# A change to a kernel

A Trainium2 kernel in raw Bass. Each change is traced through the code before it is run; then its result is given, and at the end why.

## The inputs

The reference program's inputs, by name, type and shape:

~~~text
dense_ctx: float32 [512, 16]
ids: int32 [512, 64]
tbl_0: float32 [1000, 16]
tbl_1: float32 [1250, 16]
tbl_2: float32 [125000, 16]
tbl_3: float32 [1000, 16]
tbl_4: float32 [12500, 16]
tbl_5: float32 [125000, 16]
tbl_6: float32 [1250, 16]
tbl_7: float32 [125000, 16]
tbl_8: float32 [125000, 16]
tbl_9: float32 [125000, 16]
tbl_10: float32 [12500, 16]
tbl_11: float32 [1000, 16]
tbl_12: float32 [125000, 16]
tbl_13: float32 [125000, 16]
tbl_14: float32 [125000, 16]
tbl_15: float32 [1000, 16]
tbl_16: float32 [12500, 16]
tbl_17: float32 [125000, 16]
tbl_18: float32 [1250, 16]
tbl_19: float32 [1250, 16]
tbl_20: float32 [1250, 16]
tbl_21: float32 [125000, 16]
tbl_22: float32 [1000, 16]
tbl_23: float32 [125000, 16]
tbl_24: float32 [125000, 16]
tbl_25: float32 [1250, 16]
tbl_26: float32 [125000, 16]
tbl_27: float32 [1250, 16]
tbl_28: float32 [1250, 16]
tbl_29: float32 [12500, 16]
tbl_30: float32 [12500, 16]
tbl_31: float32 [12500, 16]
tbl_32: float32 [12500, 16]
tbl_33: float32 [125000, 16]
tbl_34: float32 [12500, 16]
tbl_35: float32 [12500, 16]
tbl_36: float32 [1000, 16]
tbl_37: float32 [1250, 16]
tbl_38: float32 [1000, 16]
tbl_39: float32 [12500, 16]
tbl_40: float32 [1000, 16]
tbl_41: float32 [1250, 16]
tbl_42: float32 [1250, 16]
tbl_43: float32 [1000, 16]
tbl_44: float32 [1250, 16]
tbl_45: float32 [1250, 16]
tbl_46: float32 [12500, 16]
tbl_47: float32 [12500, 16]
tbl_48: float32 [1250, 16]
tbl_49: float32 [1000, 16]
tbl_50: float32 [1000, 16]
tbl_51: float32 [12500, 16]
tbl_52: float32 [12500, 16]
tbl_53: float32 [1000, 16]
tbl_54: float32 [1000, 16]
tbl_55: float32 [1000, 16]
tbl_56: float32 [1000, 16]
tbl_57: float32 [1250, 16]
tbl_58: float32 [1000, 16]
tbl_59: float32 [1000, 16]
tbl_60: float32 [1250, 16]
tbl_61: float32 [1250, 16]
tbl_62: float32 [1250, 16]
tbl_63: float32 [1250, 16]
W_top1: float32 [400, 512]
b_top1: float32 [512]
W_top2: float32 [512, 256]
b_top2: float32 [256]
W_top3: float32 [256, 1]
L0_rec_W0: float32 [128, 4096]
L0_rec_b0: float32 [128]
L0_rec_W1: float32 [128, 8192]
L0_rec_b1: float32 [128]
L0_rec_W2: float32 [128, 8192]
L0_rec_b2: float32 [128]
~~~

## The kernel

This version passes the check below. Parts that the changes do not touch are left out, as marked.

~~~python
from contextlib import ExitStack
import numpy as np
import concourse.bass as bass
from concourse import mybir
F32 = mybir.dt.float32
F32R = mybir.dt.float32r
I32 = mybir.dt.int32
ALU = mybir.AluOpType
ACT = mybir.ActivationFunctionType
AX = mybir.AxisListType
P = 128
BATCH, FIELDS, EMBED, HID, DENSE = 512, 64, 16, 128, 16
COLS = 512
CHUNK_B = COLS // EMBED
CHUNKS = BATCH // CHUNK_B
HALF_B = CHUNK_B // 2
SHIFTS = 8
PAIR_SHIFTS = 4
QUAD = 4
# ... lines 20 to 22 left out
TILE_B = HALF_ROWS // EMBED
HALVES, BANK_BLOCKS = 2, BLOCKS // 2
GRAM_BANKS = 2
X0_ROWS = 3 * FIELDS
X1_ROWS = HID + SHIFTS
L2_GROUPS = SHIFTS * SHIFTS // QUAD // QUAD
GROUPS = 1 + L2_GROUPS
ALL_GROUPS = CHUNKS * GROUPS
SPLIT_UNITS = 3
L1_SPLIT = 2 * QUAD
L2_SPLIT = L2_GROUPS * SPLIT_UNITS * QUAD
SPLIT_TILES = L1_SPLIT + L2_SPLIT
L1_PLAIN, L2_PLAIN = 2 * QUAD, L2_GROUPS * QUAD
# ... lines 36 to 41 stand in the diff
W2_PART = 16
F_BLOCK = 8
HALF_BLOCKS = FIELDS // F_BLOCK
GRAM_BLOCKS = 2 * HALF_BLOCKS
PLAIN_BLOCKS = W2_PART // F_BLOCK
# ... lines 47 to 52 stand in the diff
def is_plain(k):
    return k % HALF_BLOCKS < PLAIN_BLOCKS
def splits_before(k):
    return sum(not is_plain(n) for n in range(k))
class Chunk:
    def __init__(self, n, r):
        self.n, self.r = n, r
        self.par = r % 2
    def plus(self, k):
        return Chunk(self.n, self.r + k)
    def is_(self, number):
        return isinstance(self.n, int) and 2 * self.n + self.r == number
    def count(self, per_chunk, more=0):
        if isinstance(self.n, int):
            return per_chunk * (2 * self.n + self.r) + more
        return self.n * (2 * per_chunk) + (per_chunk * self.r + more)
    def turn(self, per_turn, more=0):
        if isinstance(self.n, int):
            return per_turn * (self.n + self.r // 2) + more
        return self.n * per_turn + (per_turn * (self.r // 2) + more)
class Group:
    def __init__(self, chunk, j, k=None):
        self.chunk, self.j, self.k = chunk, j, k
        self.is_first = chunk.is_(0) and j == -1
        self.has_layer1 = not chunk.is_(CHUNKS - 1)
        self.is_layer1 = self.layer1_at(0)
    def count(self, per_group, more=0):
        return self.chunk.count(GROUPS * per_group, per_group * (1 + self.j) + more)
    def layer1_at(self, back):
        j = self.j - back
        return j in (-1, 0) if self.chunk.is_(0) else self.has_layer1 and j == 2
    def before(self):
        if self.chunk.is_(0):
            return 1 + self.j, min(1 + self.j, 2)
        return 1 + self.j, 1 + (self.has_layer1 and self.j > 2)
    def units(self, more=0):
        groups, layer1 = self.before()
        return self.chunk.count(2 * GROUPS - 1, 2 * groups - layer1 + more)
    def unit_slot(self, pos):
        groups, layer1 = self.before()
        return (2 * groups - layer1 + pos // 3) % UNIT_SLOTS
    def float_slot(self, pos):
        groups, layer1 = self.before()
        return (groups + layer1 + pos // 3) % FLOAT_SLOTS
    def unit_freed(self, pos):
        past = [(0, 1)] if pos == 3 else []
        for back in range(1, 4):
            past += [(back, 1)] if self.layer1_at(back) else [(back, 3), (back, 1)]
        back, at = past[UNIT_SLOTS - 1]
        return self.freed(back, at)
    def float_freed(self, pos):
        past = [(0, 0)] if pos == 3 else []
        for back in range(1, 4):
            past += [(back, 3), (back, 0)] if self.layer1_at(back) else [(back, 0)]
        back, at = past[FLOAT_SLOTS - 1]
        return self.freed(back, at)
    def freed(self, back, at):
        if self.chunk.is_(0) and self.j - back < -1:
            return None
        return self.count(QUAD, at + 1 - QUAD * back)
    def copies(self, more=0):
        return self.chunk.count(COPIES, PAIR_SHIFTS + self.k + more)
# ... lines 115 to 121 stand in the diff
    if c.is_(1):
        return Group(c.plus(-1), 0, 0)
    return Group(c.plus(-1), 2, 4)
def layer2_group(c, i):
    if c.is_(0):
        return Group(c, i + 1, PAIR_SHIFTS + 2 * i)
# ... lines 128 to 134 stand in the diff
    with ExitStack() as ctx:
        def sb(name, shape, dt=F32):
            return ctx.enter_context(nc.sbuf_tensor(name, shape, dt))
        def ps(name, shape):
            return ctx.enter_context(nc.psum_tensor(name, shape, F32))
        def sem(name):
            return ctx.enter_context(nc.semaphore(name))
# ... lines 142 to 145 left out
        rows = sb("rows", [P, CHUNKS * HALF_B], I32)
        rows_chunk = sb("rows_chunk", [P, 2, HALF_B], I32)
# ... lines 148 to 152 left out
        w_hi = sb("w_hi", [P, SPLIT_TILES, HID], F32R)
        w_lo, w_whole = sb_twice("w_lo", "w_whole", [P, SPLIT_TILES, HID])
# ... lines 155 to 159 left out
        emb = sb("emb", [P, 2, HALF_B * EMBED])
        x0_shift = sb("x0_shift", [P, 2, SHIFTS, COLS])
        land = sb("land", [P, LAND_SLOTS, COLS])
# ... lines 163 to 165 left out
        z_sq = sb("z_sq", [FIELDS, COLS])
        x1 = sb("x1", [P, COLS])
        x2 = sb("x2", [P, COLS])
        x2t = sb("x2t", [P, COLS])
# ... lines 170 to 172 left out
        work = gram[:, :, :].rearrange("p f b -> p (f b)")
# ... lines 174 to 179 left out
        wt1_sb, wt1d_sb = x0_shift[:, 0, 0:3, :], x0_shift[0:DENSE, 0, 3, :]
        dense_sb = emb[0:DENSE, :, :].rearrange("p a n -> p (a n)")
        w2_first = x0_shift[:, 0, 4:8, :].rearrange("p k (t o) -> p (k t) o", o=HID)
        w2_parts = [w2_first] + [w_whole[:, k * W2_PART:(k + 1) * W2_PART, :] for k in range(3)]
        def gram_view(b):
            return b.rearrange("p q (h n) -> p (q h) n", h=CHUNKS // QUAD).rearrange("p c (f b) -> p c f b", f=F_BLOCK)
        gram_buffers = [gram_view(b) for b in (z_float[:, 0], z_float[:, 1], z[:, HALVES_SLOT], x0_shift[:, 1, 0:QUAD], x0_shift[:, 1, QUAD:])]
        GRAM_BUFFERS = len(gram_buffers)
        gram_hi, gram_lo = ([gram_view(b[:, slot]) for slot in range(UNIT_SLOTS)] for b in (z_hi, z_lo))
        GRAM_SLOTS = len(gram_hi)
        wt2_sb = land[:, 0:2, :].rearrange("p a (h n) -> p (a h) n", h=2)
        h1, h2, y_sb = z_float[:, 0], z_float[:, 1], z_sq[0:1, :]
        acc1 = ps("acc1", [P, COLS])
        acc2 = ps("acc2", [P, COLS])
        operand = [ps("operand_even", [P, COLS]), ps("operand_odd", [P, COLS])]
        z_ps = ps("z_ps", [P, 2, COLS])
        turn_gram_ps = ps("turn_gram_ps", [P, COLS])
# ... lines 197 to 205 stand in the diff
        w2_rounded, w2_split = sem("w2_rounded"), sem("w2_split")
        gram_rounded, gram_split = sem("gram_rounded"), sem("gram_split")
        w_rounded, w_split = sem("w_rounded"), sem("w_split")
        w0_staged = sem("w0_staged")
        rows_step, rows_ready, rows_free, rows_copied, gather_begun = (
            sem(s) for s in ("rows_step", "rows_ready", "rows_free", "rows_copied", "gather_begun"))
        w0_summed = sem("w0_summed")
        gathered = [sem("gathered_even"), sem("gathered_odd")]
        x0_stored = [sem("x0_stored_even"), sem("x0_stored_odd")]
        x0_loaded = [sem("x0_loaded_even"), sem("x0_loaded_odd")]
        x0_rest_loaded = [sem("x0_rest_loaded_even"), sem("x0_rest_loaded_odd")]
        x1_stored, gram_stored = sem("x1_stored"), sem("gram_stored")
        landed = [sem(f"landed_{s}") for s in range(LAND_SLOTS)]
        copied, squared = sem("copied"), sem("squared")
        formed = sem("formed")
        halves_formed = sem("halves_formed")
        rounded = sem("rounded")
        halves_rounded = sem("halves_rounded")
        subtracted = sem("subtracted")
        halves_split = sem("halves_split")
        used = sem("used")
        half_used = sem("half_used")
        x2_turned, x0_turned, gram_done = (sem(s) for s in ("x2_turned", "x0_turned", "gram_done"))
        x1_ready, x2_ready, x2t_ready, gram_staged = (sem(s) for s in ("x1_ready", "x2_ready", "x2t_ready", "gram_staged"))
        sum1_ready, sum2_ready, sum3_ready, block_ready = (sem(s) for s in ("sum1_ready", "sum2_ready", "sum3_ready", "block_ready"))
        bias3_ready = sem("bias3_ready")
        gram_loaded = [sem(f"gram_loaded_{s}") for s in range(GRAM_BUFFERS)]
        gram_used, sp_passed = sem("gram_used"), sem("sp_passed")
        top1_done, top2_done, top3_done = sem("top1_done"), sem("top2_done"), sem("top3_done")
        h1_ready, h2_ready, y_ready, y_stored = sem("h1_ready"), sem("h2_ready"), sem("y_ready"), sem("y_stored")
        block = ctx.enter_context(nc.Block())
        @block.sync
        def _(sp):
            def at(*offsets):
                return [x if isinstance(x, int) else sp.compute_val(x) for x in offsets]
            def wait_all(*waits):
                for s, value in [(s, at(value)[0]) for s, value in waits]:
                    sp.wait_ge(s, value)
                sp.sem_inc(sp_passed, 1)
# ... lines 245 to 253 stand in the diff
            sp.dma_start(w1_sb[:, :, :], w1).then_inc(w1_in, 16)
            def store_x0(c):
                offsets = at(*(c.count(X0_ROWS * COLS, s * (COLS // 2)) for s in range(2)))
                wait_all((gathered[c.par], c.turn(16 * HALF_B, 16 * HALF_B)))
                for s in range(2):
                    src = emb[s * FIELDS:(s + 1) * FIELDS, c.par, :].rearrange("p (r n) -> p r n", r=1)
                    dst = bass.AP(x0_scratch.tensor, offsets[s],
                                  [[COLS, FIELDS], [FIELDS * COLS, 3], [1, COLS // 2]])
                    sp.dma_start(dst, src.to_broadcast([FIELDS, 3, COLS // 2])).then_inc(x0_stored[c.par], 16)
            def load_copies(c, first, end, loaded, *waits):
                offset, = at(c.count(X0_ROWS * COLS, first * SHIFTS * COLS))
                wait_all(*waits)
                sp.dma_start(x0_shift[:, c.par, first:end], bass.AP(
# ... lines 267 to 278 stand in the diff
                else:
                    load_copies(c, 0, 1, x0_rest_loaded,
                                (x0_turned, c.count(1, -1)))
            def load_pair(c, m):
# ... lines 283 to 291 stand in the diff
                for half in range(2):
                    sp.dma_start(land[half * FIELDS:(half + 1) * FIELDS, slot, :], bass.AP(
                        x0_scratch.tensor, offsets[half], [[COLS, FIELDS], [1, COLS]])).then_inc(landed[slot], 16)
            def store_x1(c):
                offsets = at(c.count(X1_ROWS * COLS), c.count(X1_ROWS * COLS, HID * COLS))
                wait_all((x1_ready, c.count(1, 1)))
                for offset, n in zip(offsets, (HID, SHIFTS)):
                    sp.dma_start(bass.AP(x1_scratch.tensor, offset, [[COLS, n], [1, COLS]]),
                                 x1[0:n, :]).then_inc(x1_stored, 16)
# ... lines 301 to 307 stand in the diff
                sp.dma_start(land[:, g.land_slot(n), :], bass.AP(
                    x1_scratch.tensor, offset, [[COLS, P], [1, COLS]])).then_inc(landed[g.land_slot(n)], LANDED)
            def store_gram(c, half):
                offset, = at(c.count(2 * F_BLOCK * HALF_B, half * F_BLOCK * HALF_B))
                wait_all((gram_staged, c.count(BLOCKS, 2 * half + 2)))
                sp.dma_start(bass.AP(gram_scratch.tensor, offset,
                                     [[2 * CHUNKS * FIELDS * HALF_B, HID], [2 * CHUNKS * F_BLOCK * HALF_B, HALF_BLOCKS],
                                      [1, F_BLOCK * HALF_B]]),
                             gram[:, :, :].rearrange("p (k f) b -> p k (f b)", f=F_BLOCK)).then_inc(gram_stored, 16)
            def round_(c, near_end=False):
                prev, nxt = c.plus(-1), c.plus(1)
                load_x0(nxt)
                load_x0_rest(nxt)
                load_pair(nxt, 0)
                load_pair(nxt, 1)
                load_x0_base(nxt)
                if not c.is_(1):
                    store_gram(c.plus(-2), 1)
                load_pair(nxt, 2)
                load_pair(nxt, 3)
                for i in range(4, SHIFTS):
                    load_shift(c, i)
                store_gram(prev, 0)
                store_x1(nxt)
                for i in range(LAND_SLOTS):
                    load_shift(nxt, i)
                load_shift(nxt, 3)
                if not near_end:
# ... lines 336 to 356 stand in the diff
            for t, s in ((bt1_sb[:, :], bt1), (bt2_sb[:, :], bt2), (wt3_sb[:, :], wt3)):
                sp.dma_start(t, s).then_inc(top_in, 16)
            for i in range(5, SHIFTS):
                load_shift(c0, i)
            for i in range(4):
                load_shift(c1, i)
            store_x0(c0.plus(2))
            round_(c1)
# ... lines 365 to 368 left out
            round_(end.plus(-1), near_end=True)
            for par in range(2):
                sp.wait_ge(x0_stored[par], 16 * CHUNKS)
            sp.dma_start(dense_sb, dense).then_inc(top_in, 16)
            sp.wait_ge(halves_formed, Group(end.plus(-1), 4).count(2, 2))
            sp.wait_ge(x0_turned, CHUNKS - 1)
            sp.dma_start(wt1_sb, wt1).then_inc(top_in, 16)
            sp.dma_start(wt1d_sb, wt1d).then_inc(top_in, 16)
            sp.dma_start(w2_parts[0], w2[:, 0:W2_PART, :]).then_inc(w2_in[0], 16)
# ... lines 378 to 390 left out
            def load_w2(part, groups_used, units_used=0):
                sp.wait_ge(used, Group(end, groups_used).count(4, units_used))
                sp.dma_start(w2_parts[part], w2[:, part * W2_PART:(part + 1) * W2_PART, :]).then_inc(w2_in[part], 16)
# ... lines 394 to 401 left out
            sp.wait_ge(copied, CHUNKS * COPIES)
            sp.dma_start(wt2_sb, wt2).then_inc(wt2_in, 16)
            sp.wait_ge(gram_stored, 2 * 16 * (CHUNKS - 2))
            sp.wait_ge(used, QUAD * ALL_GROUPS)
# ... lines 406 to 425 left out
        def _(pool):
# ... lines 427 to 429 left out
            def gather(c, js):
                for j in js:
# ... lines 432 to 434 left out
                    ).then_inc(gathered[c.par], 16)
            def low_part(g, pos):
                slot = g.unit_slot(pos)
# ... lines 438 to 463 left out
        def _(dve):
            dve.wait_ge(ids_in, 32)
            for part, cols in enumerate((slice(0, 2 * HALF_B), slice(2 * HALF_B, CHUNKS * HALF_B))):
# ... lines 467 to 473 left out
                dve.tensor_scalar(rows[:, cols], ids_tmp[:, cols], info_sb[:, 2:3], None, ALU.add).then_inc(rows_ready, 1)
            w0_flat = w0_sb[:, :, :].rearrange("p t o -> p (t o)")
            for k in range(L1_PIECES):
                dve.wait_ge(w0_staged, k + 1)
                dve.tensor_tensor(stage[k], piece(w_whole, k), stage[k], ALU.add).then_inc(w0_summed, 1)
            for k, cols in enumerate(PLAIN_PIECES):
# ... lines 480 to 491 stand in the diff
                is_float = pos == 0 or pos == 3 and g.is_layer1
                freed = g.float_freed(pos) if is_float else g.unit_freed(pos)
                if freed is not None:
                    dve.wait_ge(used, freed)
                out = z_float[:, g.float_slot(pos)] if is_float else z[:, g.unit_slot(pos)]
                dve.tensor_tensor(out, *times(bank, QUAD, x0_tiles), ALU.mult).then_inc(formed, 1)
            def form_half(g, half, bank, x0_tiles):
                if not g.is_first or half:
                    dve.wait_ge(halves_split, g.count(2, half))
                dve.tensor_tensor(z_ps[:, :, :], *times(bank, 2, x0_tiles), ALU.mult).then_inc(halves_formed, 1)
            def split_half(g, half):
                dve.wait_ge(halves_rounded, g.count(2, half + 1))
                tiles = slice(2 * half, 2 * half + 2)
                dve.tensor_tensor(z_lo[:, HALVES_SLOT, tiles], z_ps[:, :, :],
                                  z_hi[:, HALVES_SLOT, tiles].bitcast(F32), ALU.subtract).then_inc(halves_split, 1)
            def layer1(c, pos, half=None):
# ... lines 508 to 515 stand in the diff
                    form_half(g, half, pair % 2, x0_shift[:, c.par, 1 + 2 * half:3 + 2 * half])
            def layer2(c, i, pos, half=None):
                g = layer2_group(c, i)
                if pos in (1, 2) and half != 1:
                    dve.wait_ge(copied, g.copies(pos // 2 + 1))
                if i == 0 and pos == 1:
                    dve.wait_ge(x0_rest_loaded[c.par], c.turn(32, 32))
                tile = QUAD * (pos % 2)
                if half is None:
                    form(g, pos, pos // 2, x0_shift[:, c.par, tile:tile + QUAD])
                else:
                    form_half(g, half, pos // 2, x0_shift[:, c.par, tile + 2 * half:tile + 2 * half + 2])
            def form_blocks(c):
                dve.wait_ge(x0_turned, c.count(1, 1))
                if not c.is_(0):
                    dve.wait_ge(gram_done, c.count(HALVES))
                shape = [P, BLOCKS, TILE_B, FIELDS]
                dve.tensor_tensor(
                    blocks[:, :, :, :],
                    x0t_ps[:, 0:BLOCKS, :].rearrange("p (k o) f -> p k o f", o=1).to_broadcast(shape),
# ... lines 536 to 555 left out
            def round_(c):
# ... lines 557 to 570 left out
                split_half(layer1_group(nxt), 1)
# ... lines 572 to 574 left out
                split_half(layer2_group(c, 2), 1)
                layer2(c, 3, 0)
                layer2_middle(c, 3)
                layer2(nxt, 0, 1)
                split_half(layer2_group(c, 3), 1)
# ... lines 580 to 585 stand in the diff
            dve.tensor_tensor(z_lo[:, g0.unit_slot(1)], z[:, g0.unit_slot(1)], z_hi[:, g0.unit_slot(1)].bitcast(F32),
# ... lines 587 to 592 stand in the diff
            split_half(layer1_group(c1), 1)
            sum1(c0)
            layer2(c0, 0, 1)
            layer2(c0, 0, 0)
            for i in range(L2_GROUPS):
                layer2_middle(c0, i)
                after = (c0, i + 1) if i < L2_GROUPS - 1 else (c1, 0)
                layer2(*after, 1)
                split_half(layer2_group(c0, i), 1)
                layer2(*after, 0)
            round_(c1)
# ... lines 604 to 607 left out
            round_(end.plus(-1))
            prev = end.plus(-1)
# ... lines 610 to 643 left out
        def _(act):
            def to_bank(g, n, bank, released=None):
                slot = g.land_slot(n)
                act.wait_ge(landed[slot], g.landed(n))
                if released is not None:
                    act.wait_ge(*released)
                act.activation(operand[bank][:, :], land[:, slot, :], ACT.Copy).then_inc(copied, 1)
            def released_by_layer2(g, bank):
                return (formed, g.count(3, 2)) if bank == 0 else (halves_formed, g.count(2, 2))
            def released_by_layer1(g, bank):
                return (halves_formed, g.count(2, 2)) if bank == 0 else (formed, g.count(3, 3))
            def take_rows(c):
                if c.is_(0) or c.is_(2):
                    act.wait_ge(rows_ready, 1 if c.is_(0) else 2)
                if not (c.is_(0) or c.is_(1)):
                    act.wait_ge(x0_stored[c.par], c.turn(32))
                    act.sem_inc(rows_free, 1)
                act.activation(rows_chunk[:, c.par, :], rows[:, bass.ds(c.count(HALF_B), HALF_B)], ACT.Copy).then_inc(rows_copied, 1)
            def round_unit(g, pos):
                act.wait_ge(formed, g.count(3, pos))
                act.activation(z_hi[:, g.unit_slot(pos)], z[:, g.unit_slot(pos)], ACT.Copy).then_inc(rounded, 1)
            def round_half(g, half):
                act.wait_ge(halves_formed, g.count(2, half + 1))
                if not g.is_first:
                    if half == 0:
                        act.wait_ge(half_used, g.count(1))
                    else:
                        act.wait_ge(used, g.count(4, -1))
                act.activation(z_hi[:, HALVES_SLOT, 2 * half:2 * half + 2], z_ps[:, :, :], ACT.Copy).then_inc(halves_rounded, 1)
# ... lines 673 to 679 stand in the diff
                    act.wait_ge(x1_stored, c.count(32))
                    act.wait_ge(sum1_ready, c.count(1))
                act.activation(x1[:, :], acc1[:, :], ACT.Identity, bias=bias_sb[:, 0:1]).then_inc(x1_ready, 1)
            def take_x2(c):
                act.wait_ge(used, layer2_group(c, 3).count(4, 4))
                if not c.is_(0):
                    act.wait_ge(sum2_ready, c.count(1))
                    act.wait_ge(x2_turned, c.count(1))
                act.activation(x2[:, :], acc2[:, :], ACT.Identity, bias=bias_sb[:, 1:2]).then_inc(x2_ready, 1)
            def take_x2t(c):
                act.wait_ge(x2_turned, c.count(1, 1))
                if not c.is_(0):
                    act.wait_ge(gram_done, c.count(HALVES))
                act.activation(x2t[:, :], turn_gram_ps[:, :], ACT.Copy).then_inc(x2t_ready, 1)
            def take_gram(c, half, bank):
                act.wait_ge(gram_done, c.count(HALVES, half + 1))
                if bank == 0 and not (c.is_(0) and half == 0):
                    act.wait_ge(gram_stored, c.count(32, 16 * half))
                act.activation(gram[:, :, :].rearrange("p f (k r b) -> p r k b f", k=BANK_BLOCKS, r=GRAM_BANKS)[:, bank],
                               gram_banks[bank].rearrange("p (k b f) -> p k b f", k=BANK_BLOCKS, f=FIELDS),
                               ACT.Copy).then_inc(gram_staged, 1)
            def round_(c, look_up=True):
# ... lines 702 to 738 left out
                to_bank(f, 0, 0, released_by_layer2(e, 0))
# ... lines 740 to 742 left out
                to_bank(f, 1, 1, released_by_layer2(e, 1))
                round_unit(f, 1)
                take_gram(prev, 1, 1)
            c0, c1 = Chunk(0, 0), Chunk(0, 1)
            g0, g1 = layer1_group(c0), layer1_group(c1)
            take_rows(c0)
            take_rows(c1)
            act.wait_ge(w0_in, 64)
            for k in range(L1_PIECES):
                act.activation(stage[k], w0b_split_flat[:, k * COLS:(k + 1) * COLS], ACT.Copy).then_inc(w0_staged, 1)
            for k, cols in enumerate(PLAIN_PIECES):
                act.activation(stage[L1_PIECES + k][:, 0:cols.stop - cols.start], w0b_stage[:, cols], ACT.Copy).then_inc(w0_staged, 1)
            for k in range(L1_PIECES):
# ... lines 756 to 788 stand in the diff
            round_unit(first, 1)
            for i in range(L2_GROUPS):
                g = layer2_group(c0, i)
                after = layer2_group(c0, i + 1) if i < L2_GROUPS - 1 else layer2_group(c1, 0)
                to_bank(after, 0, 0, released_by_layer2(g, 0))
                round_half(g, 0)
                round_unit(g, 3)
                if i == 0:
                    take_x1(c1)
                round_half(g, 1)
                to_bank(after, 1, 1, released_by_layer2(g, 1))
                round_unit(after, 1)
            round_(c1)
# ... lines 802 to 805 left out
            prev = end.plus(-1)
# ... lines 807 to 830 left out
            def round_w2(part):
                tiles = slice((part - 1) * W2_PART, part * W2_PART)
                act.wait_ge(w2_in[part], 16)
                act.activation(w_hi[:, tiles, :], w_whole[:, tiles, :], ACT.Copy).then_inc(w2_rounded, 1)
            def round_gram(k):
# ... lines 836 to 841 left out
                act.activation(gram_hi[n % GRAM_SLOTS], gram_buffers[k % GRAM_BUFFERS], ACT.Copy).then_inc(gram_rounded, 1)
# ... lines 843 to 856 left out
            act.activation(sums[:, 2, :], z_ps[:, 1, :], ACT.Identity, bias=bias3_sb[:, 0:1]).then_inc(sum3_ready, 1)
            act.wait_ge(top_in, 6 * 16)
            for m, bank in enumerate((acc1[:, :], operand[0][:, :], operand[1][:, :], z_ps[:, 0, :])):
                act.wait_ge(top1_done, m + 1)
                act.activation(h1[:, m, :], bank, ACT.Relu, bias=bt1_sb[:, m:m + 1]).then_inc(h1_ready, 1)
            for m, bank in enumerate((turn_gram_ps[:, :], x0t_ps[:, :, :].rearrange("p b f -> p (b f)"))):
                act.wait_ge(top2_done, m + 1)
                act.activation(h2[:, m, :], bank, ACT.Relu, bias=bt2_sb[:, m:m + 1]).then_inc(h2_ready, 1)
            act.wait_ge(top3_done, 1)
            act.activation(y_sb, acc2[0:1, :], ACT.Copy).then_inc(y_ready, 1)
        @block.tensor
        def _(pe):
            def float_unit(g, acc, weights, tile0, pos=0, start=False, stop=False):
                pe.wait_ge(formed, g.count(3, 2 if pos == 0 else 3))
                for q in range(QUAD):
                    mm = pe.matmul(acc[:, :], weights[:, tile0 + q, :], z_float[:, g.float_slot(pos), q, :],
                                   start=start and q == 0, stop=stop and q == QUAD - 1)
                mm.then_inc(used, 1)
            def split_tile(acc, tile, slot, q, stop):
                for n, (w, zz) in enumerate(((w_hi, z_hi), (w_hi, z_lo), (w_lo, z_hi))):
                    mm = pe.matmul(acc[:, :], w[:, tile, :], zz[:, slot, q, :], start=False, stop=stop and n == 2)
                return mm
            def split_unit(g, pos, acc, tile0, stop=False):
                pe.wait_ge(subtracted, g.units((pos + 1) // 2))
                for q in range(QUAD):
                    mm = split_tile(acc, tile0 + q, g.unit_slot(pos), q, stop and q == QUAD - 1)
                mm.then_inc(used, 1)
            def halves_unit(g, acc, tile0):
                for half, done in enumerate((half_used, used)):
                    pe.wait_ge(halves_split, g.count(2, half + 1))
                    for q in (2 * half, 2 * half + 1):
                        mm = split_tile(acc, tile0 + q, HALVES_SLOT, q, False)
                    mm.then_inc(done, 1)
            def layer1(c):
                g = layer1_group(c)
                pe.wait_ge(squared, c.count(1, 1))
# ... lines 893 to 925 left out
            def gram_of(c, half):
# ... lines 927 to 931 left out
                for k in range(BANK_BLOCKS):
                    b = half * BANK_BLOCKS + k
                    for r in range(GRAM_BANKS):
                        rows = slice(r * HALF_ROWS, (r + 1) * HALF_ROWS)
                        mm = pe.matmul(gram_banks[r][:, k * TILE_B * FIELDS:(k + 1) * TILE_B * FIELDS],
                                       x2t[rows, b * P:(b + 1) * P],
                                       blocks[rows, b].rearrange("p b f -> p (b f)"), start=True, stop=True)
                mm.then_inc(gram_done, 1)
            def round_(c, last=False):
                prev = c.plus(-1)
# ... lines 942 to 947 left out
                if not last:
                    layer1(c.plus(1))
                layer2(c, 2, (0,))
                gram_of(prev, 1)
                layer2(c, 2, (1, 2, 3))
# ... lines 953 to 964 stand in the diff
            turn_x0(c0)
            round_(c0.plus(1))
            with pe.Fori(0, (CHUNKS - 4) // 2) as n:
                round_(Chunk(n, 2))
                round_(Chunk(n, 3))
            end = Chunk(0, CHUNKS - 1)
            round_(end.plus(-1))
            round_(end, last=True)
            top_banks = (acc1[:, :], operand[0][:, :], operand[1][:, :], z_ps[:, 0, :])
# ... lines 974 to 980 left out
            def layer3(k):
                half, fb = k // HALF_BLOCKS, k % HALF_BLOCKS
                acc = z_ps[:, 1, half * half_b:(half + 1) * half_b]
                first, last = fb == 0, fb == HALF_BLOCKS - 1
                if is_plain(k):
                    pe.wait_ge(gram_loaded[k % GRAM_BUFFERS], 16 * (k // GRAM_BUFFERS + 1))
                    pe.wait_ge(w2_in[0], 16)
                    for f in range(F_BLOCK):
                        mm = pe.matmul(acc, w2_parts[0][:, fb * F_BLOCK + f, :], gram_buffers[k % GRAM_BUFFERS][:, :, f, :],
                                       start=first and f == 0, stop=False)
                else:
                    n = splits_before(k)
                    slot = n % GRAM_SLOTS
                    pe.wait_ge(gram_split, n + 1)
                    pe.wait_ge(w2_split, fb * F_BLOCK // W2_PART)
                    for f in range(F_BLOCK):
                        tile = (fb - PLAIN_BLOCKS) * F_BLOCK + f
                        for m, (w, g) in enumerate(((w_hi, gram_hi), (w_hi, gram_lo), (w_lo, gram_hi))):
                            mm = pe.matmul(acc, w[:, tile, :], g[slot][:, :, f, :], start=False,
                                           stop=last and f == F_BLOCK - 1 and m == 2)
                mm.then_inc(gram_used, 1)
# ... lines 1002 to 1020 left out
            for m, bank in enumerate((turn_gram_ps[:, :], x0t_ps[:, :, :].rearrange("p b f -> p (b f)"))):
                for k in range(TOP1 // P):
                    if m == 0:
                        pe.wait_ge(h1_ready, k + 1)
                    mm = pe.matmul(bank, wt2_sb[:, k, m * P:(m + 1) * P], h1[:, k, :],
                                   start=k == 0, stop=k == TOP1 // P - 1)
                mm.then_inc(top2_done, 1)
            for k in range(TOP2 // P):
                pe.wait_ge(h2_ready, k + 1)
                mm = pe.matmul(acc2[0:1, :], wt3_sb[:, k:k + 1], h2[:, k, :], start=k == 0, stop=k == TOP2 // P - 1)
            mm.then_inc(top3_done, 1)
# ... lines 1032 to 1037 stand in the diff
    g = (p + SHIFTS * k) % FIELDS
    return f.reshape(P, 16), g.reshape(P, 16)
def kernel(**inputs):
    import concourse.bacc as bacc
    from concourse.bass_utils import run_bass_kernel_spmd as run
    a = {k: np.asarray(v) for k, v in inputs.items()}
    table_list = [a[f"tbl_{f}"] for f in range(FIELDS)]
    sizes = np.array([t.shape[0] for t in table_list])
    first_row = np.concatenate([[0], np.cumsum(sizes)[:-1]])
    info = np.tile(np.stack([sizes, sizes - 1, first_row], axis=1), (2, 1)).astype(np.float32)
    ids = a["ids"].reshape(CHUNKS, 2, HALF_B, FIELDS).transpose(1, 3, 0, 2).reshape(P, CHUNKS * HALF_B)
    w0 = a["L0_rec_W0"]
    f, g = pair_fields()
    once = (f - g) % FIELDS == FIELDS // 2
    pairs = w0[:, f * FIELDS + g].transpose(1, 2, 0).reshape(P, 1, QUAD, QUAD * HID)
    pairs_turned = w0[:, g * FIELDS + f].transpose(1, 2, 0)
    pairs_turned[once] = 0
    pairs_turned = pairs_turned.reshape(P, 1, QUAD, QUAD * HID)
    squares = np.zeros((P, HID), np.float32)
# ... lines 1057 to 1063 stand in the diff
        "w0a_split": pairs[:, :, [0, 2]].reshape(P, L1_SPLIT, HID), "w0b_split": pairs_turned[:, :, [0, 2]].reshape(P, L1_SPLIT, HID),
        "w1": w1[:, :, 0].reshape(P, L2_PLAIN, HID), "w1_split": w1[:, :, 1:].reshape(P, L2_SPLIT, HID), "w2": w2,
        "bias": np.stack([a["L0_rec_b0"], a["L0_rec_b1"], a["L0_rec_b2"]], axis=1),
        "wt1": a["W_top1"][0:3 * HID].reshape(3, P, TOP1).transpose(1, 0, 2), "wt1d": a["W_top1"][3 * HID:],
        "bt1": a["b_top1"].reshape(TOP1 // P, P).T, "wt2": a["W_top2"].reshape(TOP1 // P, P, TOP2).transpose(1, 0, 2),
        "bt2": a["b_top2"].reshape(TOP2 // P, P).T, "wt3": a["W_top3"].reshape(TOP2 // P, P).T,
        "ident": np.eye(P, dtype=np.float32),
        "mask": (np.arange(P)[:, None] % HALF_ROWS // EMBED == np.arange(TILE_B)[None, :]).astype(np.float32),
    }
    arrays = {k: np.ascontiguousarray(v) for k, v in arrays.items()}
# ... lines 1074 to 1077 left out
    build(nc, out=out, **aps)
    got = run(nc, [{f"in_{k}": v for k, v in arrays.items()}], core_ids=[0])
    return got.results[0]["out_y"]
~~~

## The check

Each version is built for the chip and then run in the instruction-level simulator with its race detector on. The run must end, and the outputs must be finite and agree with the reference within bounds. A version can fail by a data race, a semaphore race, a deadlock, NaN or inf, wrong values, a read of memory that it has not written, or a refusal by the build. The simulator fills memory that was never written with NaN and refuses most reads of bytes that still belong to an earlier tile.

## Change 1, to the kernel above

~~~diff
--- before.py
+++ after.py
@@ -36,6 +36,10 @@
 FLOAT_SLOTS, UNIT_SLOTS = 2, 3
 HALVES_SLOT = UNIT_SLOTS
 L1_PAIR = {1: 0, 0: 1, 2: 2, 3: 3}
+FIRST_CHUNKS = 2
+FIRST_PAIRS = FIRST_CHUNKS * PAIR_SHIFTS
+PLACED = QUAD // 2
+TURN_COLS = P + SHIFTS * QUAD
 COPIES = PAIR_SHIFTS + SHIFTS
 LAND_SLOTS = 3
 LANDED = 2 * 16
@@ -47,6 +51,7 @@
 TOP1, TOP2 = 512, 256
 PIECE = COLS // HID
 L1_PIECES, SPLIT_PIECES = L1_SPLIT // PIECE, SPLIT_TILES // PIECE
+LATE_PIECES, STAGES = 3, 3
 PLAIN_PIECES = (slice(0, COLS), slice(COLS, 2 * COLS), slice(2 * COLS, (L1_PLAIN + 1) * HID))
 def piece(weights, k):
     return weights[:, k * PIECE:(k + 1) * PIECE, :].rearrange("p t o -> p (t o)")
@@ -115,7 +120,10 @@
     def land_slot(self, n):
         return (PAIR_SHIFTS + self.k + n) % LAND_SLOTS
     def landed(self, n):
-        return self.chunk.count(LANDED * COPIES // LAND_SLOTS, LANDED * ((PAIR_SHIFTS + self.k + n) // LAND_SLOTS + 1))
+        slot = self.land_slot(n)
+        not_loaded = sum(k % LAND_SLOTS == slot for k in range(FIRST_PAIRS))
+        return self.chunk.count(LANDED * COPIES // LAND_SLOTS,
+                                LANDED * ((PAIR_SHIFTS + self.k + n) // LAND_SLOTS + 1 - not_loaded))
 def layer1_group(c):
     if c.is_(0):
         return Group(c, -1, -PAIR_SHIFTS)
@@ -128,7 +136,7 @@
     if i < 2 or c.is_(CHUNKS - 1):
         return Group(c, i, 2 * i)
     return Group(c, i + 1, PAIR_SHIFTS + 2 * i)
-def build(nc, ids, field_info, tables, dense, w0a, w0b, w0a_split, w0b_split, w1, w1_split, w2, bias, wt1, wt1d, bt1, wt2, bt2, wt3, ident, mask, out):
+def build(nc, ids, field_info, tables, dense, w0a, w0b, w0a_split, w0b_split, w1, w1_split, w2, bias, wt1, wt1d, bt1, wt2, bt2, wt3, ident, mask, turns, pair_turns, out):
     x0_scratch = nc.dram_tensor("x0_scratch", (CHUNKS, X0_ROWS, COLS), F32, kind="Internal").ap()
     x1_scratch = nc.dram_tensor("x1_scratch", (CHUNKS, X1_ROWS, COLS), F32, kind="Internal").ap()
     gram_scratch = nc.dram_tensor("gram_scratch", (HID, HALF_BLOCKS, 2 * CHUNKS, F_BLOCK * HALF_B), F32, kind="Internal").ap()
@@ -197,9 +205,18 @@
         x0t_ps = ps("x0t_ps", [P, 2 * BLOCKS, FIELDS])
         gram_banks = [turn_gram_ps[:, :], x0t_ps[:, :, :].rearrange("p b f -> p (b f)")]
         def stage_of(k):
-            return stage[k if k < L1_PIECES else (k - L1_PIECES) % len(stage)]
+            if k < L1_PIECES:
+                return stage[k]
+            if k < SPLIT_PIECES - LATE_PIECES:
+                return stage[(k - L1_PIECES) % STAGES]
+            return stage[len(stage) - SPLIT_PIECES + k]
         stage = [z_ps[:, 0, :], z_ps[:, 1, :], acc2[:, :], turn_gram_ps[:, :],
                  x0t_ps[:, :, :].rearrange("p b f -> p (b f)")]
+        turns_sb = x2t[:, 0:2 * TURN_COLS].rearrange("p (s n) -> p s n", s=2)
+        pair_turns_sb = work.rearrange("p (s m n) -> p s m n", s=2, m=PAIR_SHIFTS)
+        turn_banks = (turn_gram_ps[:, :], x0t_ps[:, :, :].rearrange("p b f -> p (b f)"))
+        turns_in, shift_turned = sem("turns_in"), sem("shift_turned")
+        placed_even, placed_odd = sem("placed_even"), sem("placed_odd")
         ids_in, const_in, w0_in, w1_in, w1_split_in, top_in = (sem(s) for s in ("ids_in", "const_in", "w0_in", "w1_in", "w1_split_in", "top_in"))
         wt2_in = sem("wt2_in")
         w2_in = [sem(f"w2_in_{k}") for k in range(FIELDS // W2_PART)]
@@ -245,9 +262,12 @@
             sp.dma_start(ids_sb, ids).then_inc(ids_in, 16)
             sp.dma_start(info_sb[:, :], field_info).then_inc(ids_in, 16)
             sp.dma_start(w_whole[:, 0:L1_SPLIT, :], w0a_split).then_inc(w0_in, 16)
+            sp.dma_start(turns_sb, turns).then_inc(turns_in, 16)
             sp.dma_start(w0b_split_stage, w0b_split).then_inc(w0_in, 16)
             sp.dma_start(w0_sb[:, :, :], w0a).then_inc(w0_in, 16)
             sp.dma_start(w0b_stage, w0b).then_inc(w0_in, 16)
+            sp.wait_ge(rows_ready, 2)
+            sp.dma_start(pair_turns_sb, pair_turns).then_inc(turns_in, 16)
             sp.dma_start(w_whole[:, L1_SPLIT:, :], w1_split).then_inc(w1_split_in, 16)
             for t, s in ((bias_sb, bias), (ident_sb, ident), (mask_sb, mask)):
                 sp.dma_start(t[:, :], s).then_inc(const_in, 16)
@@ -267,12 +287,13 @@
                     x0_scratch.tensor, offset,
                     [[COLS, P], [SHIFTS * COLS, end - first], [1, COLS]])).then_inc(loaded[c.par], 16)
             def load_x0(c):
-                waits = [(x0_stored[c.par], c.turn(32, 32))]
-                if not (c.is_(0) or c.is_(1)):
-                    waits.append((halves_formed, Group(c.plus(-2), 4).count(2, 2)))
-                load_copies(c, 1, 5, x0_loaded, *waits)
+                load_copies(c, 1, 5, x0_loaded, (x0_stored[c.par], c.turn(32, 32)),
+                            (halves_formed, Group(c.plus(-2), 4).count(2, 2)))
             def load_x0_rest(c):
-                load_copies(c, 5, SHIFTS, x0_rest_loaded)
+                if c.is_(0) or c.is_(1):
+                    load_copies(c, 5, SHIFTS, x0_rest_loaded, (x0_stored[c.par], c.turn(32, 32)))
+                else:
+                    load_copies(c, 5, SHIFTS, x0_rest_loaded)
             def load_x0_base(c):
                 if c.is_(0) or c.is_(1):
                     load_copies(c, 0, 1, x0_rest_loaded)
@@ -283,9 +304,7 @@
                 g = layer1_group(c)
                 offsets = at(*(c.count(X0_ROWS * COLS, (half * (FIELDS + PAIR_SHIFTS) + m) * COLS) for half in range(2)))
                 slot = g.land_slot(m)
-                waits = []
-                if not (c.is_(0) and m < LAND_SLOTS):
-                    waits.append((copied, g.copies(m - LAND_SLOTS + 1)))
+                waits = [(copied, g.copies(m - LAND_SLOTS + 1))]
                 if m == LAND_SLOTS:
                     waits.append((squared, c.count(1, 1)))
                 wait_all(*waits)
@@ -301,7 +320,9 @@
             def load_shift(c, i):
                 g, n = layer2_group(c, i // 2), i % 2
                 offset, = at(c.count(X1_ROWS * COLS, i * COLS))
-                waits = [(copied, g.copies(n - LAND_SLOTS + 1))]
+                waits = []
+                if not (c.is_(0) and i < LAND_SLOTS):
+                    waits.append((copied, g.copies(n - LAND_SLOTS + 1)))
                 if i == 0:
                     waits.append((x1_stored, c.count(32, 32)))
                 wait_all(*waits)
@@ -336,21 +357,12 @@
                     store_x0(c.plus(2))
             c0, c1 = Chunk(0, 0), Chunk(0, 1)
             store_x0(c0)
-            sp.wait_ge(x0_stored[0], 32)
-            load_pair(c0, 0)
-            load_x0(c0)
-            load_pair(c0, 1)
-            load_pair(c0, 2)
             load_x0_rest(c0)
             load_x0_base(c0)
-            load_pair(c0, 3)
             store_x0(c1)
-            load_x0(c1)
-            for m in range(PAIR_SHIFTS):
-                load_pair(c1, m)
             load_x0_rest(c1)
+            load_x0_base(c1)
             store_x1(c0)
-            load_x0_base(c1)
             for i in range(5):
                 load_shift(c0, i)
             store_x1(c1)
@@ -480,12 +492,19 @@
                 bank = stage[L1_PIECES + k][:, 0:cols.stop - cols.start]
                 dve.wait_ge(w0_staged, L1_PIECES + k + 1)
                 dve.tensor_tensor(w0_flat[:, cols], w0_flat[:, cols], bank, ALU.add).then_inc(w0_summed, 1)
-            for k in range(SPLIT_PIECES):
+            def split_weights(k):
                 dve.wait_ge(w_rounded, k + 1)
                 dve.tensor_tensor(piece(w_lo, k), stage_of(k), piece(w_hi, k).bitcast(F32),
                                   ALU.subtract).then_inc(w_split, 1)
+            for k in range(SPLIT_PIECES - LATE_PIECES):
+                split_weights(k)
             dve.wait_ge(const_in, 48)
             dve.tensor_scalar(bias3_sb[:, :], bias_sb[:, 2:3], float(EMBED), None, ALU.mult).then_inc(bias3_ready, 1)
+            def place_even(c):
+                for n in range(PLACED):
+                    shift = 2 * n + 2
+                    dve.wait_ge(shift_turned, c.count(QUAD, shift))
+                    dve.tensor_copy(x0_shift[:, c.par, shift, :], turn_banks[1]).then_inc(placed_even, 1)
             def times(bank, tiles, x0_tiles):
                 return operand[bank][:, :].rearrange("p (q n) -> p q n", q=1).to_broadcast([P, tiles, COLS]), x0_tiles
             def form(g, pos, bank, x0_tiles):
@@ -508,8 +527,12 @@
                 g, pair = layer1_group(c), L1_PAIR[pos]
                 if half != 1:
                     dve.wait_ge(copied, g.copies(pair + 1))
-                if pair == 0:
-                    dve.wait_ge(x0_loaded[c.par], c.turn(16, 16))
+                if pair == 0 and (c.is_(0) or c.is_(1)):
+                    dve.wait_ge(placed_odd, c.count(PLACED, PLACED))
+                    dve.wait_ge(placed_even, c.count(PLACED, PLACED))
+                    dve.wait_ge(squared, c.count(1, 1))
+                elif pair == 0:
+                    dve.wait_ge(x0_loaded[c.par], c.turn(16))
                 if half is None:
                     form(g, pos, pair % 2, x0_shift[:, c.par, 1:5])
                 else:
@@ -580,6 +603,7 @@
                 layer2(nxt, 0, 0)
             c0, c1 = Chunk(0, 0), Chunk(0, 1)
             g0 = layer1_group(c0)
+            place_even(c0)
             layer1(c0, 1)
             layer1(c0, 0)
             dve.wait_ge(rounded, 1)
@@ -587,6 +611,9 @@
                               ALU.subtract).then_inc(subtracted, 1)
             layer1_middle(c0)
             split_half(g0, 1)
+            for k in range(SPLIT_PIECES - LATE_PIECES, SPLIT_PIECES):
+                split_weights(k)
+            place_even(c1)
             layer1(c1, 1)
             layer1(c1, 0)
             layer1_middle(c1)
@@ -673,7 +700,11 @@
             def square(c):
                 if not c.is_(0):
                     act.wait_ge(used, layer1_group(c.plus(-1)).count(4, 1))
-                act.activation(z_sq[:, :], land[0:FIELDS, layer1_group(c).land_slot(0), :], ACT.Square).then_inc(squared, 1)
+                first = c.is_(0) or c.is_(1)
+                if first:
+                    act.wait_ge(copied, layer1_group(c).copies(1))
+                src = operand[0][0:FIELDS, :] if first else land[0:FIELDS, layer1_group(c).land_slot(0), :]
+                act.activation(z_sq[:, :], src, ACT.Square).then_inc(squared, 1)
             def take_x1(c):
                 act.wait_ge(used, layer1_group(c).count(4, 4))
                 if not c.is_(0):
@@ -756,33 +787,37 @@
                 act.wait_ge(w0_summed, k + 1)
                 act.activation(piece(w_hi, k), stage[k], ACT.Copy).then_inc(w_rounded, 1)
             act.wait_ge(w1_split_in, 16)
-            for k in range(L1_PIECES, SPLIT_PIECES):
+            for k in range(L1_PIECES, SPLIT_PIECES - LATE_PIECES):
                 before = k - L1_PIECES
-                if L1_PIECES <= before < len(stage):
+                if L1_PIECES <= before < STAGES:
                     act.wait_ge(w0_summed, before + 1)
                 else:
-                    act.wait_ge(w_split, before + 1 if before < L1_PIECES else k - len(stage) + 1)
+                    act.wait_ge(w_split, before + 1 if before < L1_PIECES else k - STAGES + 1)
                 act.activation(stage_of(k), piece(w_whole, k), ACT.Copy)
                 act.activation(piece(w_hi, k), piece(w_whole, k), ACT.Copy).then_inc(w_rounded, 1)
-            to_bank(g0, 0, 0)
-            to_bank(g0, 1, 1)
+            def place_odd(c):
+                for n in range(PLACED):
+                    shift = 2 * n + 1
+                    act.wait_ge(shift_turned, c.count(QUAD, shift))
+                    act.activation(x0_shift[:, c.par, shift, :], turn_banks[0], ACT.Copy).then_inc(placed_odd, 1)
             square(c0)
-            to_bank(g0, 2, 0, (formed, 1))
+            place_odd(c0)
             round_unit(g0, 1)
-            to_bank(g0, 3, 1, (formed, 2))
+            act.wait_ge(w_split, SPLIT_PIECES - LATE_PIECES)
+            act.wait_ge(placed_even, PLACED)
+            for k in range(SPLIT_PIECES - LATE_PIECES, SPLIT_PIECES):
+                act.activation(stage_of(k), piece(w_whole, k), ACT.Copy)
+                act.activation(piece(w_hi, k), piece(w_whole, k), ACT.Copy).then_inc(w_rounded, 1)
             round_half(g0, 0)
             round_half(g0, 1)
-            take_rows(c0.plus(2))
-            to_bank(g1, 0, 0, released_by_layer1(g0, 0))
-            to_bank(g1, 1, 1, released_by_layer1(g0, 1))
             square(c1)
+            place_odd(c1)
             act.wait_ge(const_in, 48)
-            to_bank(g1, 2, 0, (formed, g1.count(3, 1)))
             round_unit(g1, 1)
             take_x1(c0)
-            to_bank(g1, 3, 1, (formed, g1.count(3, 2)))
             round_half(g1, 0)
             round_half(g1, 1)
+            take_rows(c0.plus(2))
             first = layer2_group(c0, 0)
             to_bank(first, 0, 0, released_by_layer1(g1, 0))
             to_bank(first, 1, 1, released_by_layer1(g1, 1))
@@ -953,12 +988,48 @@
                 layer2(c, 3, range(QUAD))
                 turn_x0(c)
             c0 = Chunk(0, 0)
+            def turn(c, bank, weights):
+                for s in range(2):
+                    mm = pe.matmul(bank[:, s * (COLS // 2):(s + 1) * (COLS // 2)], weights(s), emb[:, c.par, :],
+                                   start=True, stop=True)
+                return mm
+            def turn_pair(c, m):
+                turn(c, operand[m % 2][:, :], lambda s: pair_turns_sb[:, s, m, :]).then_inc(copied, 1)
+            def turn_shift(c, k):
+                odd = k % 2
+                placed = placed_odd if odd else placed_even
+                if not (c.is_(0) and k <= 2):
+                    pe.wait_ge(placed, c.count(PLACED, (k - 1) // 2))
+                turn(c, turn_banks[1 - odd], lambda s: turns_sb[:, s, SHIFTS * k:SHIFTS * k + P]).then_inc(shift_turned, 1)
+            def turn_first(c):
+                g = layer1_group(c)
+                pe.wait_ge(gathered[c.par], 16 * HALF_B)
+                if not c.is_(0):
+                    pe.wait_ge(halves_formed, g.count(2))
+                turn_pair(c, 0)
+                for k in range(1, QUAD + 1):
+                    turn_shift(c, k)
+                if not c.is_(0):
+                    pe.wait_ge(formed, g.count(3))
+                turn_pair(c, 1)
+            def turn_rest(c):
+                g = layer1_group(c)
+                pe.wait_ge(formed, g.count(3, 1))
+                pe.wait_ge(squared, c.count(1, 1))
+                turn_pair(c, 2)
+                pe.wait_ge(formed, g.count(3, 2))
+                turn_pair(c, 3)
+            pe.wait_ge(turns_in, 32)
             pe.wait_ge(w0_summed, L1_PIECES + len(PLAIN_PIECES))
+            turn_first(c0)
+            turn_rest(c0)
             pe.wait_ge(w_split, L1_PIECES)
             layer1(c0)
+            pe.wait_ge(w_split, SPLIT_PIECES)
+            turn_first(c0.plus(1))
+            turn_rest(c0.plus(1))
             layer1(c0.plus(1))
             pe.wait_ge(w1_in, 16)
-            pe.wait_ge(w_split, SPLIT_PIECES)
             pe.wait_ge(const_in, 48)
             for i in range(L2_GROUPS):
                 layer2(c0, i, range(QUAD))
@@ -1032,6 +1103,12 @@
 def shift_rows():
     p, i, k = np.meshgrid(np.arange(P), np.arange(SHIFTS), np.arange(SHIFTS), indexing="ij")
     return ((p + i) % HID) * FIELDS + (p + SHIFTS * k) % FIELDS
+def turn_matrices():
+    r, s = np.arange(P)[:, None, None], np.arange(2)[None, :, None]
+    shifts = (r // FIELDS == s) & (r % FIELDS == np.arange(TURN_COLS) % FIELDS)
+    m, p = np.arange(PAIR_SHIFTS)[:, None], np.arange(P)[None, :]
+    pairs = (r[..., None] // FIELDS == s[..., None]) & (r[..., None] % FIELDS == (p + m + PAIR_SHIFTS * (p >= FIELDS)) % FIELDS)
+    return shifts.astype(np.float32), pairs.astype(np.float32)
 def pair_fields():
     p, m, k = np.meshgrid(np.arange(P), np.arange(PAIR_SHIFTS), np.arange(1, 5), indexing="ij")
     f = (p + m + PAIR_SHIFTS * (p >= FIELDS)) % FIELDS
@@ -1057,7 +1134,9 @@
     squares[0:FIELDS] = w0[:, np.arange(FIELDS) * (FIELDS + 1)].T
     w1 = a["L0_rec_W1"][:, shift_rows().reshape(P, -1)].transpose(1, 2, 0).reshape(P, L2_GROUPS, QUAD, QUAD * HID)
     w2 = a["L0_rec_W2"].reshape(HID, HID, FIELDS).transpose(1, 2, 0)
+    turns, pair_turns = turn_matrices()
     arrays = {
+        "turns": turns, "pair_turns": pair_turns,
         "ids": ids, "field_info": info, "tables": np.concatenate(table_list, axis=0), "dense": a["dense_ctx"].T,
         "w0a": np.concatenate([pairs[:, :, [1, 3]].reshape(P, -1), squares], axis=1).reshape(P, L1_PLAIN + 1, HID),
         "w0b": np.concatenate([pairs_turned[:, :, [1, 3]].reshape(P, -1), np.zeros_like(squares)], axis=1),
~~~

### Trace

1. Hunks in order.
- Constants: FIRST_PAIRS = 8, PLACED = 2, TURN_COLS = 160, LATE_PIECES = STAGES = 3. L2_GROUPS = 4, SPLIT_TILES = 56, L1_PIECES = 2, SPLIT_PIECES = 14.
- `landed(n)` subtracts `not_loaded`.
- `build` gains `turns`, `pair_turns`.
- `stage_of` remapped; `turns_sb` aliases x2t, `pair_turns_sb` aliases `work` (gram); `turn_banks` = turn_gram_ps, x0t_ps; four new semaphores.
- SP: two loads on `turns_in`; waits changed in `load_x0`, `load_x0_rest`, `load_pair`, `load_shift`; prologue loses `load_pair` and `load_x0` of c0, c1.
- DVE: split loop cut at 11; `place_even`; new waits in `layer1`; late splits.
- ACT: `square` reads operand[0]; staging cut at 11; `place_odd`; `to_bank` of g0, g1 removed; `take_rows(c2)` moved later.
- PE: `turn_first`, `turn_rest`; `w_split` wait moved.
- Host: `turn_matrices`.

2. `landed` counts. not_loaded over k = 0..7 is 3, 3, 2 for slots 0, 1, 2. load_shift(c0, 0): k = 4, index 8, slot 2, 32·(2+1−2) = 32. i = 1: index 9, slot 0, 32·(3+1−3) = 32. i = 2: index 10, slot 1, 32. Each is the first load of its slot. Chunk 1, shift 0: k = 0, index 4, slot 1, 128 + 32·(1+1−3) = 96; slot 1 held c0 shifts 2 and 5 before, so this third load gives 96. Counts agree. PE supplies eight `copied` increments in place of eight `to_bank`, so `copies` is unchanged; ACT's first increment is behind `formed` of g1, which is behind PE's eighth.

3. `stage_of`. k = 0, 1 use stage 0, 1; k = 2..10 cycle stages 0, 1, 2; k = 11, 12, 13 use stage[5−14+k] = 2, 3, 4 (acc2, turn_gram_ps, x0t_ps). ACT waits: k = 2, 3 on w_split 1, 2; k = 4 on w0_summed 3; k = 5..10 on w_split k−2, the previous user. Closed.

4. First PE writes to turn banks. Stages 3, 4 are read by the plain sums, covered by `pe.wait_ge(w0_summed, 5)`. turn_shift k = 3 waits placed_odd 1, k = 4 waits placed_even 1; for c1, k = 1 waits placed_odd 2, k = 3 waits 3. Each matmul writes 256 fp32 columns of one bank with start=True; the second clears bits only, the data of the first half stays. Operands are fp32 SBUF.

5. Late staging overwrites turn banks. Bank 1: `act.wait_ge(placed_even, PLACED)`. Bank 0: PE's writes are covered by `shift_turned` 3. Its last reader is ACT's own second `place_odd` copy, with `round_unit(g0, 1)` between; that waits formed ≥ 1, and DVE's first form waits placed_odd ≥ 2. So that read is complete. acc2: `w_split` ≥ 11. PE's c1 turns wait `w_split` ≥ 14. Closed.

6. DVE reads a late stage after `w_rounded` k+1, which rides on the second activation of the pair, not on the one that writes the stage. The Trainium skill, PSUM page, states that ScalarE's queue is strict FIFO and that engine-attached updates fire on completion; the later instruction of that FIFO carries the signal. The pattern is unchanged from the early loop.

7. operand banks for c0. operand[0] after pair 0 is read by ACT `square` and DVE `form`. Could both read the bank at once? `dve.wait_ge(squared, c.count(1, 1))` at pos 1 (pair 0) closes it. turn_pair 2 waits formed 1 and squared 1; turn_pair 3 waits formed 2. For c1, turn_pair 0 waits halves_formed 2 (bank 0 halves of g0), turn_pair 1 waits formed 3 (pos 3, bank 1). These match `released_by_layer1`.

8. Deadlock run. PE: turn_first(c0) needs place_odd (after square, needing copied 1) and place_even (after DVE's eleven splits, fed by ACT earlier). DVE forms; ACT round_unit, late staging (w_split 11, placed_even 2 both met), round_half 0, 1. DVE split_half(g0, 1), then late splits with w_rounded 14 met. PE layer1(c0), w_split 14, turn_first(c1). ACT square(c1) waits used 1 and copied 5; PE gives both. turn_shift(c1) needs place_odd(c1) after it and DVE place_even(c1). No cycle. take_rows(c2) later: SP's store_x0(c2) stands after shifts of c0 and c1, which need ACT copies that follow take_rows(c2) in ACT order. No cycle there either.

9. `x0_loaded`: c2 is now the first load of parity 0; turn(16) = 16·1. c3: 16·(0+1) or 16·n with n as looped, one less than before. Consistent.

10. emb now has a new reader: PE turns read `emb[:, c.par]`. Who overwrites it? The gather of c2 (par 0) follows take_rows(c2), which on ACT follows round_half(g1, 1). That waits halves_formed of g1, behind `copied` 7, PE's turn_pair(c1, 2), so all c0 turns are done. Par 0 is closed. The gather of c3 follows take_rows(c3) in round_(c1), later than `to_bank(first, 1, 1)` waiting formed of g1 pos 3, behind copied 8. The pool's waits are left out.

11. Aliases. x2t is written by take_x2t after x2_turned, and gram by take_gram after gram_done; both come from PE instructions after all turns. pair_turns needs 2·4·128 = 1024 columns; gram stores HALF_BLOCKS·F_BLOCK·HALF_B = 8·128 = 1024. turns needs 320 of 512; slice end 32+128 = 160. The earlier aliases of `work` (lines 174 to 179) are left out; `sp.wait_ge(rows_ready, 2)` covers the id computation only.

12. x0_shift aliases. Tiles 1..4 par 0 are written by place copies. w0b stages are defined in left-out lines; all their readers precede w0_summed 5, which PE waits before any turn, so placing is ordered. The DMA into tiles 5..7 and 0 of c0 waits x0_stored as before. For c1, load_x0_rest formerly followed load_pair(c1, 3), waiting copies and squared; now it waits x0_stored[1] only, and load_x0_base(c1) moved ahead of store_x1(c0). If a prologue stage sits in x0_shift par 1, only gathered[1] orders it; take_rows(c1) precedes the staging on ACT. The alias lines are left out, so this stays open.

13. land. Slots 0..2 are first written by load_shift(c0, 0..2), after x1_stored 32, and no longer read before that. Slot reuse by load_pair(c2, ·): waits copied, and for m = 3 also squared; `square(c2)` waits that relied on ACT order lie in round_, unchanged.

14. Values. Pair m row p: old load reads scratch row m+p for p < 64 and 68+m+(p−64), field (p+m+4) mod 64; `pairs` matches. Shift k: field (p+8k) mod 64, matrix column 8k+p mod 64; half s picks partitions s·64. One-hot fp32 products should be exact or close. Square reads pair 0 rows 0..63, the same data.

15. z_ps: form_half for g0 half 0 has no wait; stages 0, 1 last read by DVE splits 9, 10 on the same engine, with place_even and forms between; the first form waits placed_even, so they are complete. acc2 as late stage 11: PE layer2 follows w_split 14.

16. Weighing. Counts agree, no cycle appears, each new bank reuse has a wait. The riskiest new access is the late staging into turn_gram_ps and x0t_ps, closed by `act.wait_ge(placed_even, PLACED)`, the formed chain and `pe.wait_ge(w_split, SPLIT_PIECES)`. Open items rest on left-out alias lines. A pass is forecast, with a data race the likeliest alternative.

Verdict before the run: it passes the check (chance of passing: 66 in 100).

### Result

The version passed the check. It also gave the right result on a Trainium2 chip.

## Why change 1 passed

A near version failed with a data race:

~~~text
PsumBankConflict: PSUM bank conflict (core 0): DVE READ(operand_even) and the earlier Activation READ(operand_even) both use PSUM bank 2, partitions 0-31, and nothing orders them: the earlier instruction is Activation instruction #30 and engine DVE is only synchronized with Activation instructions through #29.
Prior Instruction I-2110 : ACT Activation wait:S[copied]>=1 out=[dt.float32@z_sq_set:[[512, 64], [1, 512]]] in=[dt.float32@operand_even_set:[[512, 64], [1, 512]], 0, 1, 0] func=ActivationFunctionType.Square  update:S[squared]++1
[cut]
~~~

From that version to this one:

~~~diff
--- before.py
+++ after.py
@@ -531,4 +531,5 @@
                     dve.wait_ge(placed_odd, c.count(PLACED, PLACED))
                     dve.wait_ge(placed_even, c.count(PLACED, PLACED))
+                    dve.wait_ge(squared, c.count(1, 1))
                 elif pair == 0:
                     dve.wait_ge(x0_loaded[c.par], c.turn(16))
@@ -800,6 +801,6 @@
                     act.wait_ge(shift_turned, c.count(QUAD, shift))
                     act.activation(x0_shift[:, c.par, shift, :], turn_banks[0], ACT.Copy).then_inc(placed_odd, 1)
+            square(c0)
             place_odd(c0)
-            square(c0)
             round_unit(g0, 1)
             act.wait_ge(w_split, SPLIT_PIECES - LATE_PIECES)
@@ -810,6 +811,6 @@
             round_half(g0, 0)
             round_half(g0, 1)
+            square(c1)
             place_odd(c1)
-            square(c1)
             act.wait_ge(const_in, 48)
             round_unit(g1, 1)
~~~

The change gives operand[0] a second PSUM reader. For the first two chunks `square` reads `operand[0][0:FIELDS, :]` on ScalarE, and `form` reads the same bank on VectorE at pair 0. The Trainium skill, PSUM — Partial Sum Buffer, states that two engines on one bank and quadrant at once raise a collision error, reads against reads included, with wrong data.

`dve.wait_ge(squared, c.count(1, 1))` closes this: VectorE waits for `squared` 1 in chunk 0 and 2 in chunk 1. A second guard is the order `square(c0)` before `place_odd(c0)` (likewise c1), since VectorE also waits `placed_odd` for copies that now follow the Square; a version with the reorder alone is not run.

The near version has neither. There the Square follows `place_odd`, so `placed_odd` covers ScalarE only up to the copy before it. The message shows this: the Square I-2110 reading `operand_even` is Activation instruction #30, VectorE is synchronized through #29, and both use bank 2, partitions 0-31. Message and skill page agree.

The earlier kernel was safe because `square` read `land` in SBUF, and the ScalarE writes into `operand` were ordered before VectorE's reads by `copied` and after them by `formed` or `halves_formed`.

The trace in hindsight. Step 7 decided it: it asked whether `square` and `form` could read the bank together and closed it with the `squared` wait. Step 16 ranked late staging as riskiest instead.

Step 9 is false in "16·n with n as looped": for c3 as `Chunk(n, 3)`, `turn(16)` gives 16·n + 16, which is 16 at n = 0 and agrees with its 16·(0+1). Step 2 names the wrong semaphore for the first ScalarE increment of `copied`: `released_by_layer1(g1, 0)` waits for `halves_formed` of g1, not `formed`, and that this lies behind the eighth increment from TensorE rests on the order inside `layer1_middle`, which is not printed.

Steps 10, 11 and 12 rested on left-out pool waits and alias lines, step 13 on unprinted parts of `round_`, and step 14 guessed "exact or close". The clean run settles these for the checker, and the chip run gave right values.

To carry over. When a change moves a ScalarE read from SBUF to a PSUM bank that VectorE also reads, check that a semaphore, or a chain of them through another engine, orders the two reads, and that the first increment is made by the earlier read or by a later compute instruction or drain of the same engine, not an earlier one.
